# First raw-Bass version of the DLRM tower: embedding gathers, per-sample pair products on the tensor engine, and a three-layer MLP over four batch tiles

A Trainium2 kernel in raw Bass, reviewed for correctness before it was run.

## The reference

~~~python
import numpy as np
import jax
import jax.numpy as jnp
def _softmax(x, axis=-1):
    return jax.nn.softmax(x, axis=axis)
def _gelu(x):
    return jax.nn.gelu(x, approximate=True)
def _silu(x):
    return jax.nn.silu(x)
def _sigmoid(x):
    return jax.nn.sigmoid(x)
def _layernorm(x, axis=-1, eps=1e-05):
    m = jnp.mean(x, axis=axis, keepdims=True)
    v = jnp.var(x, axis=axis, keepdims=True)
    return (x - m) / jnp.sqrt(v + eps)
def _scatter_add(tgt, idx, src, axis=0):
    return tgt.at[idx].add(src)
def _segment_sum(src, seg, n):
    return jax.ops.segment_sum(src, seg, n)
kernel_name = 'mk_dlrm_tower_d1_rec_r8_315771'
def setup_inputs(seed: int=0):
    np.random.seed(seed)
    _w = jnp.asarray
    def _rec_inputs():
        import jax
        import jax.numpy as jnp
        _tk = jax.random.key(seed)
        ids = jnp.stack([jax.random.randint(jax.random.fold_in(_tk, 200 + f), (512,), 0, v, jnp.int32) for f, v in enumerate([12500, 1250, 125000, 12500, 12500, 1250, 1000, 1000, 12500, 1000, 12500, 1250, 12500, 1250, 1000, 12500, 1000, 1000, 1000, 1250, 1250, 12500, 1250, 1250, 1250, 1250])], axis=1)
        tbl_0 = 0.05 * jax.random.normal(jax.random.fold_in(_tk, 500 + 0), (12500, 128), jnp.float32)
        tbl_1 = 0.05 * jax.random.normal(jax.random.fold_in(_tk, 500 + 1), (1250, 128), jnp.float32)
        tbl_2 = 0.05 * jax.random.normal(jax.random.fold_in(_tk, 500 + 2), (125000, 128), jnp.float32)
        tbl_3 = 0.05 * jax.random.normal(jax.random.fold_in(_tk, 500 + 3), (12500, 128), jnp.float32)
        tbl_4 = 0.05 * jax.random.normal(jax.random.fold_in(_tk, 500 + 4), (12500, 128), jnp.float32)
        tbl_5 = 0.05 * jax.random.normal(jax.random.fold_in(_tk, 500 + 5), (1250, 128), jnp.float32)
        tbl_6 = 0.05 * jax.random.normal(jax.random.fold_in(_tk, 500 + 6), (1000, 128), jnp.float32)
        tbl_7 = 0.05 * jax.random.normal(jax.random.fold_in(_tk, 500 + 7), (1000, 128), jnp.float32)
        tbl_8 = 0.05 * jax.random.normal(jax.random.fold_in(_tk, 500 + 8), (12500, 128), jnp.float32)
        tbl_9 = 0.05 * jax.random.normal(jax.random.fold_in(_tk, 500 + 9), (1000, 128), jnp.float32)
        tbl_10 = 0.05 * jax.random.normal(jax.random.fold_in(_tk, 500 + 10), (12500, 128), jnp.float32)
        tbl_11 = 0.05 * jax.random.normal(jax.random.fold_in(_tk, 500 + 11), (1250, 128), jnp.float32)
        tbl_12 = 0.05 * jax.random.normal(jax.random.fold_in(_tk, 500 + 12), (12500, 128), jnp.float32)
        tbl_13 = 0.05 * jax.random.normal(jax.random.fold_in(_tk, 500 + 13), (1250, 128), jnp.float32)
        tbl_14 = 0.05 * jax.random.normal(jax.random.fold_in(_tk, 500 + 14), (1000, 128), jnp.float32)
        tbl_15 = 0.05 * jax.random.normal(jax.random.fold_in(_tk, 500 + 15), (12500, 128), jnp.float32)
        tbl_16 = 0.05 * jax.random.normal(jax.random.fold_in(_tk, 500 + 16), (1000, 128), jnp.float32)
        tbl_17 = 0.05 * jax.random.normal(jax.random.fold_in(_tk, 500 + 17), (1000, 128), jnp.float32)
        tbl_18 = 0.05 * jax.random.normal(jax.random.fold_in(_tk, 500 + 18), (1000, 128), jnp.float32)
        tbl_19 = 0.05 * jax.random.normal(jax.random.fold_in(_tk, 500 + 19), (1250, 128), jnp.float32)
        tbl_20 = 0.05 * jax.random.normal(jax.random.fold_in(_tk, 500 + 20), (1250, 128), jnp.float32)
        tbl_21 = 0.05 * jax.random.normal(jax.random.fold_in(_tk, 500 + 21), (12500, 128), jnp.float32)
        tbl_22 = 0.05 * jax.random.normal(jax.random.fold_in(_tk, 500 + 22), (1250, 128), jnp.float32)
        tbl_23 = 0.05 * jax.random.normal(jax.random.fold_in(_tk, 500 + 23), (1250, 128), jnp.float32)
        tbl_24 = 0.05 * jax.random.normal(jax.random.fold_in(_tk, 500 + 24), (1250, 128), jnp.float32)
        tbl_25 = 0.05 * jax.random.normal(jax.random.fold_in(_tk, 500 + 25), (1250, 128), jnp.float32)
        _rk = jax.random.fold_in(_tk, 7)
        r_dense_features = 7.22013e-05 + 1.00017 * jax.random.normal(jax.random.fold_in(_rk, 101), (512, 128), jnp.float32)
        W_top1 = 0.0456912 * jax.random.normal(jax.random.fold_in(_tk, 801), (479, 512), jnp.float32)
        W_top2 = 0.0441942 * jax.random.normal(jax.random.fold_in(_tk, 802), (512, 256), jnp.float32)
        W_top3 = 0.0625 * jax.random.normal(jax.random.fold_in(_tk, 803), (256, 1), jnp.float32)
        b_top1 = jnp.zeros((512,), jnp.float32)
        b_top2 = jnp.zeros((256,), jnp.float32)
        return (r_dense_features, ids, tbl_0, tbl_1, tbl_2, tbl_3, tbl_4, tbl_5, tbl_6, tbl_7, tbl_8, tbl_9, tbl_10, tbl_11, tbl_12, tbl_13, tbl_14, tbl_15, tbl_16, tbl_17, tbl_18, tbl_19, tbl_20, tbl_21, tbl_22, tbl_23, tbl_24, tbl_25, W_top1, b_top1, W_top2, b_top2, W_top3)
    r_dense_features, ids, tbl_0, tbl_1, tbl_2, tbl_3, tbl_4, tbl_5, tbl_6, tbl_7, tbl_8, tbl_9, tbl_10, tbl_11, tbl_12, tbl_13, tbl_14, tbl_15, tbl_16, tbl_17, tbl_18, tbl_19, tbl_20, tbl_21, tbl_22, tbl_23, tbl_24, tbl_25, W_top1, b_top1, W_top2, b_top2, W_top3 = _rec_inputs()
    def _L0_rec_setup():
        import jax, jax.numpy as jnp
        import numpy as np
        FEATURE_NUM = 27
        key = jax.random.key(seed)
        k1, k2 = jax.random.split(key)
        B, N, D = (8192, FEATURE_NUM - 1, 128)
        dense_features = jax.random.normal(k1, (B, D), dtype=jnp.float32)
        sparse_features = jax.random.normal(k2, (B, N, D), dtype=jnp.float32)
        return {'dense_features': dense_features, 'sparse_features': sparse_features}
    _L0_rec_all = _L0_rec_setup()
    _L0_rec_in = {k: v for k, v in _L0_rec_all.items() if k in ()}
    del _L0_rec_all
    return {'r_dense_features': r_dense_features, 'ids': ids, 'tbl_0': tbl_0, 'tbl_1': tbl_1, 'tbl_2': tbl_2, 'tbl_3': tbl_3, 'tbl_4': tbl_4, 'tbl_5': tbl_5, 'tbl_6': tbl_6, 'tbl_7': tbl_7, 'tbl_8': tbl_8, 'tbl_9': tbl_9, 'tbl_10': tbl_10, 'tbl_11': tbl_11, 'tbl_12': tbl_12, 'tbl_13': tbl_13, 'tbl_14': tbl_14, 'tbl_15': tbl_15, 'tbl_16': tbl_16, 'tbl_17': tbl_17, 'tbl_18': tbl_18, 'tbl_19': tbl_19, 'tbl_20': tbl_20, 'tbl_21': tbl_21, 'tbl_22': tbl_22, 'tbl_23': tbl_23, 'tbl_24': tbl_24, 'tbl_25': tbl_25, 'W_top1': W_top1, 'b_top1': b_top1, 'W_top2': W_top2, 'b_top2': b_top2, 'W_top3': W_top3}
def reference(r_dense_features, ids, tbl_0, tbl_1, tbl_2, tbl_3, tbl_4, tbl_5, tbl_6, tbl_7, tbl_8, tbl_9, tbl_10, tbl_11, tbl_12, tbl_13, tbl_14, tbl_15, tbl_16, tbl_17, tbl_18, tbl_19, tbl_20, tbl_21, tbl_22, tbl_23, tbl_24, tbl_25, W_top1, b_top1, W_top2, b_top2, W_top3):
    import jax
    import jax.numpy as jnp
    def _L0_rec_ref(dense_features, sparse_features):
        import jax, jax.numpy as jnp
        import numpy as np
        FEATURE_NUM = 27
        combined = jnp.concatenate([dense_features[:, None, :], sparse_features], axis=1)
        interactions = jnp.einsum('bfd,bgd->bfg', combined, combined)
        iu, ju = jnp.triu_indices(FEATURE_NUM, k=1)
        return interactions[:, iu, ju]
    e = jnp.stack([tbl_0[ids[:, 0]], tbl_1[ids[:, 1]], tbl_2[ids[:, 2]], tbl_3[ids[:, 3]], tbl_4[ids[:, 4]], tbl_5[ids[:, 5]], tbl_6[ids[:, 6]], tbl_7[ids[:, 7]], tbl_8[ids[:, 8]], tbl_9[ids[:, 9]], tbl_10[ids[:, 10]], tbl_11[ids[:, 11]], tbl_12[ids[:, 12]], tbl_13[ids[:, 13]], tbl_14[ids[:, 14]], tbl_15[ids[:, 15]], tbl_16[ids[:, 16]], tbl_17[ids[:, 17]], tbl_18[ids[:, 18]], tbl_19[ids[:, 19]], tbl_20[ids[:, 20]], tbl_21[ids[:, 21]], tbl_22[ids[:, 22]], tbl_23[ids[:, 23]], tbl_24[ids[:, 24]], tbl_25[ids[:, 25]]], axis=1)
    z = _L0_rec_ref(r_dense_features, e)
    z = z.reshape(z.shape[0], -1)
    h = jnp.concatenate([z, r_dense_features], axis=1)
    h = jnp.maximum(h @ W_top1 + b_top1, 0.0)
    h = jnp.maximum(h @ W_top2 + b_top2, 0.0)
    y = h @ W_top3
    return y
_drawn_inputs = setup_inputs
def setup_inputs(seed=0):
    import zlib
    import numpy as np
    out = dict(_drawn_inputs(seed))
    spreads = {'b_top1': (0.0, 0.1), 'b_top2': (0.0, 0.1)}
    factors = {}
    for name, (base, spread) in spreads.items():
        noise = np.random.default_rng([zlib.crc32(name.encode()), seed]).standard_normal(out[name].shape)
        drawn = base * np.exp(spread * noise) if base else spread * noise
        out[name] = jnp.asarray(drawn.astype(out[name].dtype))
    for name, factor in factors.items():
        out[name] = (out[name] * factor).astype(out[name].dtype)
    return out
~~~

## The kernel

A first version; none has passed the check yet.

The kernel gathers 26 embedding rows per sample and transposes dense and sparse features so that the embedding dimension lies on partitions. One small matmul per sample then forms its 27×27 Gram matrix, with four samples placed in the four PSUM quadrants. VectorE 32×32 transposes bring the products back to one sample per partition, and a cyclic-shift layout packs the 351 distinct pairs contiguously, with the rows of W_top1 permuted on the host to match. Three MLP layers run transposed, with bias and ReLU split between VectorE and ScalarE, and every dependency is an explicit semaphore.

~~~python
import concourse.bass as bass
from concourse import mybir
from contextlib import ExitStack
def dlrm_tower(nc, ids, dense, tables, w1_pairs, w1_dense, b1, w2, b2, w3, out):
    fp32 = mybir.dt.float32
    ALU = mybir.AluOpType
    ACT = mybir.ActivationFunctionType
    P = 128
    BATCH = out.shape[1]
    TILES = BATCH // P
    D = dense.shape[1]
    NT = len(tables)
    NF = NT + 1
    QUAD = 4
    NQ = -(-NF // QUAD)
    SHIFTS = NF // 2
    PITCH = NF + SHIFTS
    KI = 9
    KP = NF // KI
    H1, H2 = w1_dense.shape[1], w2.shape[1]
    M1, M2 = H1 // P, H2 // P
    BLK = 32
    QUADRANTS = P // BLK
    def quad_features(q):
        return range(QUAD * q, min(QUAD * q + QUAD, NF))
    def quad_samples_sem(q):
        return 16 * sum(1 for f in quad_features(q) if f > 0)
    ctx = ExitStack()
    with ctx:
        def sb(name, shape, dt=fp32):
            return ctx.enter_context(nc.sbuf_tensor(name, shape, dt))
        def ps(name, shape):
            return ctx.enter_context(nc.psum_tensor(name, shape, fp32))
        def sem(name):
            return ctx.enter_context(nc.semaphore(name))
        ids_sb = sb("ids_sb", [P, TILES, NT], mybir.dt.int32)
        emb = sb("emb", [P, TILES, NF, D])
        identity = sb("identity", [P, P])
        feat_t = sb("feat_t", [P, BATCH * NF + BLK - NF])
        feat_v = feat_t[:, 0:BATCH * NF].rearrange("p (b f) -> p b f", f=NF)
        pairs = sb("pairs", [P, BLK * PITCH])
        packed = sb("packed", [P, 2, NF * SHIFTS])
        pairs_t = sb("pairs_t", [KI * SHIFTS, TILES, KP, P])
        h1_t = sb("h1_t", [P, TILES, M1, P])
        h2_t = sb("h2_t", [P, TILES, M2, P])
        y_row = sb("y_row", [1, BATCH])
        w1p_sb = sb("w1p_sb", [KI * SHIFTS, KP, H1])
        w1d_sb = sb("w1d_sb", [P, H1])
        w2_sb = sb("w2_sb", [P, M1, H2])
        w3_sb = sb("w3_sb", [P, M2])
        b1_sb = sb("b1_sb", [P, M1])
        b2_sb = sb("b2_sb", [P, M2])
        tr_ps = [ps(f"tr_ps{i}", [P, QUAD, P]) for i in range(2)]
        gram_ps = ps("gram_ps", [P, BLK, BLK])
        pairs_t_ps = ps("pairs_t_ps", [P, QUAD, P])
        h1_ps = ps("h1_ps", [P, M1, P])
        h2_ps = ps("h2_ps", [P, M2, P])
        y_ps = ps("y_ps", [P, 512])
        ids_in = sem("ids_in")
        dense_in = sem("dense_in")
        weights_in = sem("weights_in")
        identity_zero = sem("identity_zero")
        identity_ready = sem("identity_ready")
        tail_zero = sem("tail_zero")
        gathered = [[sem(f"gathered_{t}_{q}") for q in range(NQ)] for t in range(TILES)]
        quad_transposed = sem("quad_transposed")
        quad_copied = [sem("quad_copied_dve"), sem("quad_copied_act")]
        gram_ready = sem("gram_ready")
        pairs_ready = sem("pairs_ready")
        packed_ready = sem("packed_ready")
        pairs_transposed = sem("pairs_transposed")
        pairs_t_ready = sem("pairs_t_ready")
        h1_summed = sem("h1_summed")
        h1_ready = [sem("h1_ready_dve"), sem("h1_ready_act")]
        h2_summed = sem("h2_summed")
        h2_ready = [sem("h2_ready_dve"), sem("h2_ready_act")]
        y_summed = sem("y_summed")
        y_ready = sem("y_ready")
        y_out = sem("y_out")
        block = ctx.enter_context(nc.Block())
        @block.sync
        def _(sp):
            sp.dma_start(ids_sb[:], ids).then_inc(ids_in, 16)
            sp.dma_start(emb[:, :, 0, :], dense.rearrange("(t p) d -> p t d", p=P)).then_inc(dense_in, 16)
            for dst, src in ((w1p_sb[:], w1_pairs), (w1d_sb[:], w1_dense),
                             (w2_sb[:], w2.rearrange("(k p) n -> p k n", p=P)),
                             (b1_sb[:], b1), (b2_sb[:], b2), (w3_sb[:], w3)):
                sp.dma_start(dst, src).then_inc(weights_in, 16)
            sp.wait_ge(y_ready, TILES)
            sp.dma_start(out, y_row[:]).then_inc(y_out, 16)
            sp.wait_ge(y_out, 16)
        @block.gpsimd
        def _(pool):
            nc.gpsimd.memset(feat_t[:, BATCH * NF:], 0.0).then_inc(tail_zero, 1)
            nc.gpsimd.memset(identity[:], 0.0).then_inc(identity_zero, 1)
            pool.wait_ge(identity_zero, 1)
            nc.gpsimd.affine_select(out=identity[:], in_=identity[:], compare_op=ALU.not_equal, fill=1.0,
                                    base=0, pattern=[[-1, P]], channel_multiplier=1).then_inc(identity_ready, 1)
            pool.wait_ge(ids_in, 16)
            for t in range(TILES):
                for q in range(NQ):
                    for f in quad_features(q):
                        if f > 0:
                            pool.indirect_dma_start(
                                emb[:, t, f, :], None, tables[f - 1],
                                bass.IndirectOffsetOnAxis(ap=ids_sb[:, t, f - 1:f], axis=0),
                            ).then_inc(gathered[t][q], 16)
        def copy_quad(eng, copy, n):
            t, q = divmod(n, NQ)
            fs = quad_features(q)
            eng.wait_ge(quad_transposed, n + 1)
            copy(feat_v[:, t * P:(t + 1) * P, fs[0]:fs[-1] + 1].rearrange("p b f -> p f b"),
                 tr_ps[n % 2][:, 0:len(fs), :]).then_inc(quad_copied[n % 2], 1)
        @block.vector
        def _(dve):
            def mlp_steps(t):
                dve.wait_ge(pairs_transposed, t + 1)
                nc.vector.tensor_copy(pairs_t[:, t, :, :], pairs_t_ps[0:KI * SHIFTS, 0:KP, :]).then_inc(
                    pairs_t_ready, 1)
                for m in range(0, M1, 2):
                    if t == 0 and m == 0:
                        dve.wait_ge(weights_in, 96)
                    dve.wait_ge(h1_summed, M1 * t + m + 1)
                    nc.vector.tensor_scalar(h1_t[:, t, m, :], h1_ps[:, m, :], b1_sb[:, m:m + 1], 0.0,
                                            ALU.add, ALU.max).then_inc(h1_ready[0], 1)
                dve.wait_ge(h2_summed, M2 * t + 1)
                nc.vector.tensor_scalar(h2_t[:, t, 0, :], h2_ps[:, 0, :], b2_sb[:, 0:1], 0.0,
                                        ALU.add, ALU.max).then_inc(h2_ready[0], 1)
                dve.wait_ge(y_summed, t + 1)
                nc.vector.tensor_copy(y_row[:, t * P:(t + 1) * P], y_ps[0:1, t * P:(t + 1) * P]).then_inc(y_ready, 1)
            for t in range(TILES):
                for n in range(t * NQ, (t + 1) * NQ):
                    if n % 2 == 0:
                        copy_quad(dve, nc.vector.tensor_copy, n)
                dve.wait_ge(gram_ready, t + 1)
                if t >= 1:
                    dve.wait_ge(packed_ready, t)
                by_j = gram_ps[:].rearrange("p g j -> p j g")
                to_j = pairs[:].rearrange("p (i j) -> p j i", j=PITCH)
                nc.vector.transpose(to_j[:, 1:NF, :], by_j[:, 1:NF, :])
                nc.vector.transpose(to_j[:, NF:PITCH, :], by_j[:, 0:SHIFTS, :]).then_inc(pairs_ready, 1)
                dve.wait_ge(pairs_ready, t + 1)
                if t >= 2:
                    dve.wait_ge(pairs_transposed, t - 1)
                rows = pairs[:, 1:1 + NF * (PITCH + 1)].rearrange("p (i s) -> p i s", i=NF)
                nc.vector.tensor_copy(packed[:, t % 2, :].rearrange("p (i s) -> p i s", i=NF),
                                      rows[:, :, 0:SHIFTS]).then_inc(packed_ready, 1)
                mlp_steps(t)
        @block.scalar
        def _(act):
            act.wait_ge(weights_in, 96)
            for t in range(TILES):
                for n in range(t * NQ, (t + 1) * NQ):
                    if n % 2 == 1:
                        copy_quad(act, nc.scalar.copy, n)
                for m in range(1, M1, 2):
                    act.wait_ge(h1_summed, M1 * t + m + 1)
                    nc.scalar.activation(h1_t[:, t, m, :], h1_ps[:, m, :], ACT.Relu,
                                         bias=b1_sb[:, m:m + 1]).then_inc(h1_ready[1], 1)
                act.wait_ge(h2_summed, M2 * t + 2)
                nc.scalar.activation(h2_t[:, t, 1, :], h2_ps[:, 1, :], ACT.Relu,
                                     bias=b2_sb[:, 1:2]).then_inc(h2_ready[1], 1)
        @block.tensor
        def _(pe):
            pe.wait_ge(identity_ready, 1)
            pe.wait_ge(dense_in, 16)
            pe.wait_ge(tail_zero, 1)
            for t in range(TILES):
                for n in range(t * NQ, (t + 1) * NQ):
                    q = n - t * NQ
                    pe.wait_ge(gathered[t][q], quad_samples_sem(q))
                    if n >= 2:
                        pe.wait_ge(quad_copied[n % 2], n // 2)
                    for k, f in enumerate(quad_features(q)):
                        last = nc.tensor.transpose(tr_ps[n % 2][:, k, :], emb[:, t, f, :], identity[:])
                    last.then_inc(quad_transposed, 1)
                n = (t + 1) * NQ
                pe.wait_ge(quad_copied[0], (n + 1) // 2)
                pe.wait_ge(quad_copied[1], n // 2)
                if t >= 1:
                    pe.wait_ge(pairs_ready, t)
                for g in range(BLK):
                    for c in range(QUADRANTS):
                        at = (t * P + BLK * c + g) * NF
                        last = nc.tensor.matmul(gram_ps[BLK * c:BLK * (c + 1), g, 0:NF],
                                                feat_t[:, at:at + BLK], feat_t[:, at:at + NF],
                                                start=True, stop=True)
                last.then_inc(gram_ready, 1)
                pe.wait_ge(packed_ready, t + 1)
                if t >= 1:
                    pe.wait_ge(pairs_t_ready, t)
                for k in range(KP):
                    last = nc.tensor.transpose(pairs_t_ps[0:KI * SHIFTS, k, :],
                                               packed[:, t % 2, KI * SHIFTS * k:KI * SHIFTS * (k + 1)],
                                               identity[:])
                last.then_inc(pairs_transposed, 1)
                if t == 0:
                    pe.wait_ge(weights_in, 96)
                pe.wait_ge(pairs_t_ready, t + 1)
                for m in range(M1):
                    if t >= 1:
                        pe.wait_ge(h1_ready[m % 2], (M1 // 2) * (t - 1) + m // 2 + 1)
                    units = slice(m * P, (m + 1) * P)
                    nc.tensor.matmul(h1_ps[:, m, :], w1d_sb[:, units], feat_v[:, t * P:(t + 1) * P, 0],
                                     start=True, stop=False)
                    for k in range(KP):
                        last = nc.tensor.matmul(h1_ps[:, m, :], w1p_sb[:, k, units], pairs_t[:, t, k, :],
                                                start=False, stop=(k == KP - 1))
                    last.then_inc(h1_summed, 1)
                for m in range(M2):
                    if t >= 1:
                        pe.wait_ge(h2_ready[m], t)
                    for k in range(M1):
                        if m == 0:
                            pe.wait_ge(h1_ready[k % 2], (M1 // 2) * t + k // 2 + 1)
                        last = nc.tensor.matmul(h2_ps[:, m, :], w2_sb[:, k, m * P:(m + 1) * P], h1_t[:, t, k, :],
                                                start=(k == 0), stop=(k == M1 - 1))
                    last.then_inc(h2_summed, 1)
                for k in range(M2):
                    pe.wait_ge(h2_ready[k], t + 1)
                    last = nc.tensor.matmul(y_ps[0:1, t * P:(t + 1) * P], w3_sb[:, k:k + 1], h2_t[:, t, k, :],
                                            start=(k == 0), stop=(k == M2 - 1))
                last.then_inc(y_summed, 1)
_TABLES = 26
_FEATURES = _TABLES + 1
def _pair_rows():
    import numpy as _np
    row = {}
    for a in range(_FEATURES):
        for b in range(a + 1, _FEATURES):
            row[a, b] = len(row)
    rows = [row[min(i, (i + s) % _FEATURES), max(i, (i + s) % _FEATURES)]
            for i in range(_FEATURES) for s in range(1, _FEATURES // 2 + 1)]
    return _np.array(rows)
def kernel(**inputs):
    import numpy as _np
    import concourse.bacc as _bacc
    from concourse import mybir as _mybir
    from concourse.bass_utils import run_bass_kernel_spmd as _run
    ids = _np.asarray(inputs["ids"])
    w1 = _np.asarray(inputs["W_top1"])
    batch = ids.shape[0]
    rows = _pair_rows()
    laid_out = {
        "ids": ids.reshape(batch // 128, 128, _TABLES).transpose(1, 0, 2),
        "dense": _np.asarray(inputs["r_dense_features"]),
        "w1_pairs": w1[rows].reshape(3, len(rows) // 3, -1).transpose(1, 0, 2),
        "w1_dense": w1[len(rows):],
        "b1": _np.asarray(inputs["b_top1"]).reshape(-1, 128).T,
        "w2": _np.asarray(inputs["W_top2"]),
        "b2": _np.asarray(inputs["b_top2"]).reshape(-1, 128).T,
        "w3": _np.asarray(inputs["W_top3"]).reshape(-1, 128).T,
    }
    for f in range(_TABLES):
        laid_out[f"tbl_{f}"] = _np.asarray(inputs[f"tbl_{f}"])
    nc = _bacc.Bacc("TRN2", target_bir_lowering=False, num_devices=1)
    arrays, aps = {}, {}
    for name, a in laid_out.items():
        a = _np.ascontiguousarray(a)
        arrays[f"in_{name}_dram"] = a
        aps[name] = nc.dram_tensor(f"in_{name}_dram", a.shape, _mybir.dt.from_np(a.dtype),
                                   kind="ExternalInput").ap()
    out = nc.dram_tensor("out_dram", (1, batch), _mybir.dt.float32, kind="ExternalOutput").ap()
    dlrm_tower(nc, aps["ids"], aps["dense"], [aps[f"tbl_{f}"] for f in range(_TABLES)],
               aps["w1_pairs"], aps["w1_dense"], aps["b1"], aps["w2"], aps["b2"], aps["w3"], out)
    r = _run(nc, [arrays], core_ids=[0])
    return r.results[0]["out_dram"].reshape(batch, 1)
~~~

## The check

The check is the build for the chip, then a run in the instruction-level simulator with its race detector on. The run must end, and the outputs must be finite and agree with the reference within bounds. The ways it can end:

A. it passes
B. a data race: two accesses to the same memory (SBUF, PSUM or DRAM) that nothing orders, a PSUM bank conflict among them
C. a semaphore race: a wait that different increments can meet, or an increment or clear that is not ordered with a wait and can change what the wait sees
D. deadlock or hang: instructions wait on each other for ever, whether the build finds the cycle, the simulator stops, or the run times out
E. NaN or inf turns up in an output or on the way
F. wrong values: finite, but they differ from the reference by more than the check allows
G. a read of memory that was never written or still holds another tile's data, or an access out of bounds
H. the build refuses the kernel: no space, an operand or instruction that the hardware rules do not allow, or a check of the builder such as low-precision accumulation
I. the chip stops the program with an error

## The review, before the run

Sizes: TILES=4, NF=27, NQ=7, SHIFTS=13, PITCH=40, KI=9, KP=3, M1=4, M2=2.

**Gram operands (least trusted).** The stationary operand is `feat_t[:, at:at + BLK]`, which is 32 columns, while a sample owns only 27. The other five columns are features 0–4 of the next sample.
- Inside a tile they are written, because PE waits for every `quad_copied` of that tile.
- For c=3, g=31, `at = (t*128+127)*27`, so the read ends at column `(t+1)*3456 + 5`. For t=0 these are columns 3456–3460, the first sample of tile 1.
- Those columns are filled by the copies of quads 7 and 8, which wait for `quad_transposed` ≥ 8 and 9. PE issues those transposes only after tile 0's Gram and MLP, so the columns have never been written when they are read.
- The same happens at t=1 and t=2. `feat_t[:, BATCH * NF:]` zeroes only the five columns after the whole batch, which covers t=3 alone.

The simulator holds NaN there. Only output rows 27–31 of that block are affected: partitions 123–127, g=31. The VectorE transposes move them to `pairs[127, 1080:]`. `rows[:, :, 0:SHIFTS]` ends at 1 + 26·41 + 12 = 1079, so they never reach the output. The fault is therefore the read itself, rather than a wrong result.

**PSUM banks.** `h1_ps` is exactly 2 KiB, one bank if aligned. After `h1_summed` for m=0, VectorE reads slice 0 while PE writes slice 1. ScalarE's slice 1 can also overlap VectorE's slice 2, and `h2_ps` has the same shape of hazard. The Trainium skill's page "PSUM — Partial Sum Buffer" says that two engines in one bank and quadrant collide even at disjoint columns. A bank-level race check would object, but this lies after the first Gram. `tr_ps` alternates between two banks and is ordered. Space is 15 KiB, or 16 KiB padded, so it fits.

**Accumulation bits.** Groups sharing a bank run one after another, so a later `start=True` clears no open group. Safe.

**Semaphores.**
- `gathered[t][q]`: 48, then 64 five times, then 48. All are full counts.
- `weights_in`: six DMAs, 96 awaited.
- `quad_copied`: `n // 2` before reuse; `(n+1)//2` and `n//2` before the Gram. These match the parity split across odd NQ.
- `h1_ready`: two increments per engine per tile, awaited as `2t + k//2 + 1`.
- `h2_ready`, `pairs_t_ready`, `packed_ready` and `y_ready`: consistent over all four trips.

**Reuse.** `gram_ps` waits for `pairs_ready`, `pairs` for `packed_ready`, `packed[t % 2]` for `pairs_transposed` ≥ t−1, and `pairs_t_ps` for `pairs_t_ready`. The late write over the over-read columns is ordered behind the Gram by PE program order.

**Deadlock.** VectorE and ScalarE finish tile t's MLP before copying tile t+1's quads. PE needs none of those copies before then. No cycle.

**Layout.** `pairs[s, 40i + j]` holds the pair product, with j=27..39 repeating j=0..12. The packed row i starts at 41i+1, so j runs from i+1 to i+13, which matches `_pair_rows`. The unwritten column j=0 is never read. Transposes read only Gram columns 0–26, all written. Dense weights use feature 0. Correct.

**Build.** SBUF use is about 150 KB per partition. Output start partitions 0/32/64/96 match the column tiles in "TensorE: Matmul & The Clock Gate". The 3-D access patterns in the VectorE transpose are the remaining doubt.

**Numerics.** fp32 throughout; no concern.

The first expected failure is the Gram matmul of sample 127 in tile 0. It may be reported as a never-written read or as a NaN on the way.

A 0.09, B 0.17, C 0.02, D 0.02, E 0.23, F 0.03, G 0.35, H 0.08, I 0.01

Forecast: G.

## The result

The version read memory that it had not written, or went out of bounds.

~~~text
RuntimeError: Attempt to read data for sbuf tensor feat_t (id: 9) accessed memory that's partially uninitialized
~~~

## The repair

A later version passed the same check. Against the failing version:

~~~diff
--- before.py
+++ after.py
@@ -36,8 +36,8 @@
         ids_sb = sb("ids_sb", [P, TILES, NT], mybir.dt.int32)
         emb = sb("emb", [P, TILES, NF, D])
         identity = sb("identity", [P, P])
-        feat_t = sb("feat_t", [P, BATCH * NF + BLK - NF])
-        feat_v = feat_t[:, 0:BATCH * NF].rearrange("p (b f) -> p b f", f=NF)
+        feat_t = sb("feat_t", [P, TILES, P * NF + BLK - NF])
+        feat_v = feat_t[:, :, 0:P * NF].rearrange("p t (b f) -> p t b f", f=NF)
         pairs = sb("pairs", [P, BLK * PITCH])
         packed = sb("packed", [P, 2, NF * SHIFTS])
         pairs_t = sb("pairs_t", [KI * SHIFTS, TILES, KP, P])
@@ -52,10 +52,11 @@
         b2_sb = sb("b2_sb", [P, M2])
         tr_ps = [ps(f"tr_ps{i}", [P, QUAD, P]) for i in range(2)]
         gram_ps = ps("gram_ps", [P, BLK, BLK])
+        h1_ps = [ps(f"h1_ps{i}", [P, QUAD, P]) for i in range(2)]
+        y_bank = ps("y_bank", [P, QUAD, P])
         pairs_t_ps = ps("pairs_t_ps", [P, QUAD, P])
-        h1_ps = ps("h1_ps", [P, M1, P])
-        h2_ps = ps("h2_ps", [P, M2, P])
-        y_ps = ps("y_ps", [P, 512])
+        h2_ps = [y_bank[:, 0, :], pairs_t_ps[:, QUAD - 1, :]]
+        y_ps = y_bank[0:1, 1, :]
         ids_in = sem("ids_in")
         dense_in = sem("dense_in")
         weights_in = sem("weights_in")
@@ -91,7 +92,7 @@
             sp.wait_ge(y_out, 16)
         @block.gpsimd
         def _(pool):
-            nc.gpsimd.memset(feat_t[:, BATCH * NF:], 0.0).then_inc(tail_zero, 1)
+            nc.gpsimd.memset(feat_t[:, :, P * NF:], 0.0).then_inc(tail_zero, 1)
             nc.gpsimd.memset(identity[:], 0.0).then_inc(identity_zero, 1)
             pool.wait_ge(identity_zero, 1)
             nc.gpsimd.affine_select(out=identity[:], in_=identity[:], compare_op=ALU.not_equal, fill=1.0,
@@ -109,7 +110,7 @@
             t, q = divmod(n, NQ)
             fs = quad_features(q)
             eng.wait_ge(quad_transposed, n + 1)
-            copy(feat_v[:, t * P:(t + 1) * P, fs[0]:fs[-1] + 1].rearrange("p b f -> p f b"),
+            copy(feat_v[:, t, :, fs[0]:fs[-1] + 1].rearrange("p b f -> p f b"),
                  tr_ps[n % 2][:, 0:len(fs), :]).then_inc(quad_copied[n % 2], 1)
         @block.vector
         def _(dve):
@@ -121,13 +122,13 @@
                     if t == 0 and m == 0:
                         dve.wait_ge(weights_in, 96)
                     dve.wait_ge(h1_summed, M1 * t + m + 1)
-                    nc.vector.tensor_scalar(h1_t[:, t, m, :], h1_ps[:, m, :], b1_sb[:, m:m + 1], 0.0,
+                    nc.vector.tensor_scalar(h1_t[:, t, m, :], h1_ps[m % 2][:, m // 2, :], b1_sb[:, m:m + 1], 0.0,
                                             ALU.add, ALU.max).then_inc(h1_ready[0], 1)
                 dve.wait_ge(h2_summed, M2 * t + 1)
-                nc.vector.tensor_scalar(h2_t[:, t, 0, :], h2_ps[:, 0, :], b2_sb[:, 0:1], 0.0,
+                nc.vector.tensor_scalar(h2_t[:, t, 0, :], h2_ps[0], b2_sb[:, 0:1], 0.0,
                                         ALU.add, ALU.max).then_inc(h2_ready[0], 1)
                 dve.wait_ge(y_summed, t + 1)
-                nc.vector.tensor_copy(y_row[:, t * P:(t + 1) * P], y_ps[0:1, t * P:(t + 1) * P]).then_inc(y_ready, 1)
+                nc.vector.tensor_copy(y_row[:, t * P:(t + 1) * P], y_ps).then_inc(y_ready, 1)
             for t in range(TILES):
                 for n in range(t * NQ, (t + 1) * NQ):
                     if n % 2 == 0:
@@ -155,10 +156,10 @@
                         copy_quad(act, nc.scalar.copy, n)
                 for m in range(1, M1, 2):
                     act.wait_ge(h1_summed, M1 * t + m + 1)
-                    nc.scalar.activation(h1_t[:, t, m, :], h1_ps[:, m, :], ACT.Relu,
+                    nc.scalar.activation(h1_t[:, t, m, :], h1_ps[m % 2][:, m // 2, :], ACT.Relu,
                                          bias=b1_sb[:, m:m + 1]).then_inc(h1_ready[1], 1)
                 act.wait_ge(h2_summed, M2 * t + 2)
-                nc.scalar.activation(h2_t[:, t, 1, :], h2_ps[:, 1, :], ACT.Relu,
+                nc.scalar.activation(h2_t[:, t, 1, :], h2_ps[1], ACT.Relu,
                                      bias=b2_sb[:, 1:2]).then_inc(h2_ready[1], 1)
         @block.tensor
         def _(pe):
@@ -181,14 +182,14 @@
                     pe.wait_ge(pairs_ready, t)
                 for g in range(BLK):
                     for c in range(QUADRANTS):
-                        at = (t * P + BLK * c + g) * NF
+                        at = (BLK * c + g) * NF
                         last = nc.tensor.matmul(gram_ps[BLK * c:BLK * (c + 1), g, 0:NF],
-                                                feat_t[:, at:at + BLK], feat_t[:, at:at + NF],
+                                                feat_t[:, t, at:at + BLK], feat_t[:, t, at:at + NF],
                                                 start=True, stop=True)
                 last.then_inc(gram_ready, 1)
                 pe.wait_ge(packed_ready, t + 1)
                 if t >= 1:
-                    pe.wait_ge(pairs_t_ready, t)
+                    pe.wait_ge(h2_ready[1], t)
                 for k in range(KP):
                     last = nc.tensor.transpose(pairs_t_ps[0:KI * SHIFTS, k, :],
                                                packed[:, t % 2, KI * SHIFTS * k:KI * SHIFTS * (k + 1)],
@@ -198,27 +199,27 @@
                     pe.wait_ge(weights_in, 96)
                 pe.wait_ge(pairs_t_ready, t + 1)
                 for m in range(M1):
-                    if t >= 1:
-                        pe.wait_ge(h1_ready[m % 2], (M1 // 2) * (t - 1) + m // 2 + 1)
+                    if t >= 1 or m >= 2:
+                        pe.wait_ge(h1_ready[m % 2], (M1 // 2) * t + m // 2)
                     units = slice(m * P, (m + 1) * P)
-                    nc.tensor.matmul(h1_ps[:, m, :], w1d_sb[:, units], feat_v[:, t * P:(t + 1) * P, 0],
+                    nc.tensor.matmul(h1_ps[m % 2][:, m // 2, :], w1d_sb[:, units], feat_v[:, t, :, 0],
                                      start=True, stop=False)
                     for k in range(KP):
-                        last = nc.tensor.matmul(h1_ps[:, m, :], w1p_sb[:, k, units], pairs_t[:, t, k, :],
+                        last = nc.tensor.matmul(h1_ps[m % 2][:, m // 2, :], w1p_sb[:, k, units], pairs_t[:, t, k, :],
                                                 start=False, stop=(k == KP - 1))
                     last.then_inc(h1_summed, 1)
                 for m in range(M2):
-                    if t >= 1:
-                        pe.wait_ge(h2_ready[m], t)
+                    if t >= 1 and m == 0:
+                        pe.wait_ge(y_ready, t)
                     for k in range(M1):
                         if m == 0:
                             pe.wait_ge(h1_ready[k % 2], (M1 // 2) * t + k // 2 + 1)
-                        last = nc.tensor.matmul(h2_ps[:, m, :], w2_sb[:, k, m * P:(m + 1) * P], h1_t[:, t, k, :],
+                        last = nc.tensor.matmul(h2_ps[m], w2_sb[:, k, m * P:(m + 1) * P], h1_t[:, t, k, :],
                                                 start=(k == 0), stop=(k == M1 - 1))
                     last.then_inc(h2_summed, 1)
                 for k in range(M2):
                     pe.wait_ge(h2_ready[k], t + 1)
-                    last = nc.tensor.matmul(y_ps[0:1, t * P:(t + 1) * P], w3_sb[:, k:k + 1], h2_t[:, t, k, :],
+                    last = nc.tensor.matmul(y_ps, w3_sb[:, k:k + 1], h2_t[:, t, k, :],
                                             start=(k == 0), stop=(k == M2 - 1))
                 last.then_inc(y_summed, 1)
 _TABLES = 26
~~~

## Which parts matter

Each of these was run through the same check:

- only the part of the repair at lines 39 to 58 (from `feat_t = sb("feat_t", [P, BATCH * NF + BLK - NF])`) of the failing version: was refused by the build ("IndexError: slice (Some(13824), None, None) for dimension 1 is out of range [0, 4] for [128, 4, 3461] /   line 265, in kernel: dlrm_tower(nc, aps["ids"], aps["dense"], [aps[f"tbl_{f}"] for f in range(_TABLES)], /   line 93, in dlrm_tower: @block.gpsimd")
- only the part of the repair at lines 94 to 112 (from `nc.gpsimd.memset(feat_t[:, BATCH * NF:], 0.0).then_inc(tail_zero, 1)`) of the failing version: was refused by the build ("IndexError: too many indices for AP: access pattern is 2-dimensional, but 3 were indexed /   line 264, in kernel: dlrm_tower(nc, aps["ids"], aps["dense"], [aps[f"tbl_{f}"] for f in range(_TABLES)], /   line 92, in dlrm_tower: @block.gpsimd")
- only the part of the repair at lines 124 to 161 (from `nc.vector.tensor_scalar(h1_t[:, t, m, :], h1_ps[:, m, :], b1_sb[:, m:m`) of the failing version: was refused by the build ("IndexError: too many indices for AP: access pattern is 2-dimensional, but 3 were indexed /   line 264, in kernel: dlrm_tower(nc, aps["ids"], aps["dense"], [aps[f"tbl_{f}"] for f in range(_TABLES)], /   line 114, in dlrm_tower: @block.vector")
- only the part of the repair at lines 184 to 191 (from `at = (t * P + BLK * c + g) * NF`) of the failing version: was refused by the build ("IndexError: too many indices for AP: access pattern is 2-dimensional, but 3 were indexed /   line 264, in kernel: dlrm_tower(nc, aps["ids"], aps["dense"], [aps[f"tbl_{f}"] for f in range(_TABLES)], /   line 163, in dlrm_tower: @block.tensor")
- only the part of the repair at lines 201 to 212 (from `if t >= 1:`) of the failing version: was refused by the build ("IndexError: too many indices for AP: access pattern is 2-dimensional, but 3 were indexed /   line 264, in kernel: dlrm_tower(nc, aps["ids"], aps["dense"], [aps[f"tbl_{f}"] for f in range(_TABLES)], /   line 163, in dlrm_tower: @block.tensor")
- only the part of the repair at lines 216 to 221 (from `last = nc.tensor.matmul(h2_ps[:, m, :], w2_sb[:, k, m * P:(m + 1) * P]`) of the failing version: was refused by the build ("AssertionError: matmul output partition dimension mismatch: expected 128 (lhsT free dimension), but got 2 /   line 264, in kernel: dlrm_tower(nc, aps["ids"], aps["dense"], [aps[f"tbl_{f}"] for f in range(_TABLES)], /   line 163, in dlrm_tower: @block.tensor")

## Why

The message names `feat_t` and says that one read of it was only partly initialised. It gives no instruction and no column, so the rest comes from the code.

The Gram step takes its stationary operand 32 columns wide, `feat_t[:, at:at + BLK]`, because it fills a 32-partition quadrant. A sample owns only NF = 27 columns. In the flat layout, with `at = (t * P + BLK * c + g) * NF`, the other five columns are features 0 to 4 of the next sample.

For every sample of a tile except the last, those columns belong to the same tile. PE has waited for that tile's copies through `pe.wait_ge(quad_copied[0], (n + 1) // 2)` and `pe.wait_ge(quad_copied[1], n // 2)`. With n = 7 at t = 0 these are 4 and 3, which covers all seven quads.

The last sample of tile 0 is c = 3, g = 31, hence sample 127 and the last Gram matmul of that trip. Its `at` is 127 · 27 = 3429, so it reads columns 3429 to 3460. Tile 0 ends at column 3455, and columns 3456 to 3460 belong to sample 128.

Features 0 to 3 of that sample come from quad 7 and feature 4 from quad 8. Their copies wait in `eng.wait_ge(quad_transposed, n + 1)` for counts 8 and 9. PE produces those counts only in trip t = 1, after this matmul in program order. So 27 of the 32 columns were written and five were not, which fits "partially uninitialized".

The only other filler is `feat_t[:, BATCH * NF:]`, columns 13824 to 13828, which serves only the last sample of the batch. Tiles 1 and 2 would meet the same gap. The other reads of `feat_t`, the 27-column moving operand and the dense column for layer one, touch only the current tile's copied columns.

The repair gives each tile its own slot, `[P, TILES, P * NF + BLK - NF]`, with five spare columns. `nc.gpsimd.memset(feat_t[:, :, P * NF:], 0.0)` zeroes all four tails, and `at = (BLK * c + g) * NF` restarts in each tile. Sample 127 now reads columns 3429 to 3460 of a 3461-column slot, so it ends exactly on the tail. The existing `pe.wait_ge(tail_zero, 1)` orders the memset before the read.

This cures the read: it no longer reaches into another tile, and what it finds is a defined zero. The changes to `feat_v`, `copy_quad` and the layer-one operand `feat_v[:, t, :, 0]` only follow the new shape.

The rest of the diff is about PSUM: two `h1_ps` banks, `y_bank`, `h2_ps` split over `y_bank` and `pairs_t_ps`, and the changed `h1_ready`, `h2_ready` and `y_ready` waits. It touches no byte of `feat_t` and cannot affect this message. It does separate a real overlap. In the failing version `h1_ps` is 2 KiB per partition, and PE goes on to slice 1 while VectorE may still be reading slice 0.

The runs of single parts decide little. All six were refused at the build because the shapes or indices of each part do not match the unchanged rest of the failing version. The first of them mixes the `feat_t` and PSUM changes, so no run separates the two halves. Applying only the `feat_t` lines was not run, and whether the checker would then have stopped on the PSUM sharing is not settled.

## On a chip

By the code, probably only the checker objects to this read: stale bytes in five stationary columns can reach only output rows 27 to 31 of the last sample's block in each of tiles 0 to 2, since a matmul computes `lhsT.T @ rhs` (the Trainium skill, "TensorE: Matmul & The Clock Gate"). The transposes put those rows at `pairs[127, 1080:]`, while packing reads up to index 1079, so they never reach the output. This concerns the read alone; the unordered sharing of `h1_ps` could still collide on a chip. No chip run is shown.

## The review in hindsight

The review forecast G and named the read that the code supports. The deciding step was to compare the operand's width of 32 with the sample's 27 columns and then take the last sample of a tile: "so the read ends at column `(t+1)*3456 + 5`". It then asked when those columns are written, and found quads 7 and 8 behind PE's own next trip. It also saw that the zeroed tail "covers t=3 alone".

Following the five rows on to `pairs[127, 1080:]` was useful as well. It ruled out wrong values as the effect and left the read itself or a NaN on the way. The review left open which of the two would be reported, and the run settled that in favour of the read.

Its PSUM paragraph concerned a separate hazard and placed it after the first Gram, so it did not displace the forecast. The repair changed that area too, though no run shows it failing.

## What to carry to other kernels

When an operand is padded to a hardware block size, compute the last column it touches for the last item of every tile, and find who writes those columns before that trip. Padding at the end of the whole buffer covers only the last tile if the tiles are filled one after another. Values that a plain matmul takes in and that are thrown away later still count as reads, so the simulator refuses them when they were never written. Give each tile its own initialised tail, and order the fill before the first reader.
